# A change to a kernel

A Trainium2 kernel in Tile. Each change is traced through the code before it is run; then its result is given, and at the end why.

## The inputs

From the reference program:

~~~python
kernel_name = 'mk_adaln_ffn_d1_seqx_r2_fff9f0'
~~~

The reference program's inputs, by name, type and shape:

~~~text
x: float32 [4, 1024, 512]
cond_256: float32 [4, 128]
L0_cond_q_right: float32 [4, 128]
L0_cond_spectral_gate: float32 [1, 1, 1, 128]
L0_ffn_gate_w: float32 [8, 512]
L0_ffn_fc1_w: float32 [8, 2048, 512]
L0_ffn_fc1_b: float32 [8, 1, 2048]
L0_ffn_fc2_w: float32 [8, 2048, 512]
L0_ffn_fc2_b: float32 [8, 1, 512]
~~~

## The kernel

This version passes the check below.

~~~python
from contextlib import ExitStack
import concourse.bass as bass
import concourse.tile as tile
from concourse import mybir
from concourse.masks import make_identity, make_upper_triangular
from concourse._compat import with_exitstack
F32 = mybir.dt.float32
BF16 = mybir.dt.bfloat16
I32 = mybir.dt.int32
AF = mybir.ActivationFunctionType
ALU = mybir.AluOpType
AX = mybir.AxisListType
PSUM = bass.MemoryType.PSUM
P = 128
D = 512
NJ = 4
E = 8
K = 2
H = 2048
N = 4096
NT = N // P
CAP = K * (N // E)
NS = E * CAP // P
HALF = 512
PER = HALF // P
NG = 4
HG = H // NG
HB = HG // 2
NHC = H // P
DB = D // 2
EPS = 1e-8
SIGN_L = ((1, -1, -1, -1), (1, 1, -1, 1), (1, 1, 1, -1), (1, -1, 1, 1))
SIGN_R = ((1, 1, 1, 1), (-1, 1, -1, 1), (-1, 1, 1, -1), (-1, -1, 1, 1))
@with_exitstack
def kernel_body(
    ctx: ExitStack,
    tc: tile.TileContext,
    x: bass.AP,
    xt: bass.AP,
    quat: bass.AP,
    gw: bass.AP,
    b1: bass.AP,
    w1: bass.AP,
    w2: bass.AP,
    b2: bass.AP,
    out: bass.AP,
):
    nc = tc.nc
    V = nc.vector
    const = ctx.enter_context(tc.tile_pool(name="const", bufs=1))
    wpool = ctx.enter_context(tc.tile_pool(name="wpool", bufs=2))
    wsum = ctx.enter_context(tc.tile_pool(name="wsum", bufs=1))
    dram = ctx.enter_context(tc.tile_pool(name="dram", bufs=1, space=bass.MemoryType.DRAM))
    choice = dram.tile([N, 4], F32, name="choice")
    q_sb = const.tile([P, 9], F32, name="q_sb")
    gw_sb = const.tile([P, NJ, E], F32, name="gw_sb")
    b1_sb = const.tile([P, E, NHC], F32, name="b1_sb")
    nc.scalar.dma_start(q_sb, quat)
    nc.scalar.dma_start(gw_sb, gw)
    nc.scalar.dma_start(b1_sb, b1)
    ident = const.tile([P, P], F32, name="ident")
    make_identity(nc, ident)
    M = const.tile([P, NJ, NJ], F32, name="M")
    slot_tok = const.tile([P, NS], I32, name="slot_tok")
    slot_add = const.tile([P, NS], I32, name="slot_add")
    def load_w1(k):
        e, g = divmod(k, NG)
        w = wpool.tile([P, 2, 2, 2, HB], F32, tag="w1", name=f"w1_{k}")
        nc.sync.dma_start(w, w1[e, g])
        return w
    def load_w2(k):
        e, g = divmod(k, NG)
        w = wpool.tile([P, 2, 2, D], F32, tag="w2", name=f"w2_{k}")
        nc.sync.dma_start(
            w, w2[e, g * HG : (g + 1) * HG, :].rearrange("(a c p) d -> p a c d", p=P, c=2)
        )
        return w
    def sums(pool, tag, k, shape, b11, b12, b21, b22, minus=False):
        t = [pool.tile(shape, F32, tag=f"{tag}{i}", name=f"{tag}{i}_{k}") for i in range(4)]
        G = nc.gpsimd
        steps = [
            lambda: G.tensor_tensor(t[0], b12, b11, ALU.subtract),
            lambda: G.tensor_tensor(t[1], b22, t[0], ALU.subtract),
            lambda: G.tensor_tensor(t[2], *((b12, b22) if minus else (b22, b12)), ALU.subtract),
            lambda: G.tensor_tensor(t[3], b21, t[1], ALU.subtract),
        ]
        return [b11, b21, b22, t[3], t[0], t[1], t[2]], steps
    def left1(k, w):
        s = [wsum.tile([P, 2, HB], F32, tag=f"s{i}", name=f"s{i}_{k}") for i in range(4)]
        G = nc.gpsimd
        steps = [
            lambda: G.tensor_tensor(s[0], w[:, 1, 0], w[:, 1, 1], ALU.add),
            lambda: G.tensor_tensor(s[1], s[0], w[:, 0, 0], ALU.subtract),
            lambda: G.tensor_tensor(s[2], w[:, 0, 0], w[:, 1, 0], ALU.subtract),
            lambda: G.tensor_tensor(s[3], w[:, 0, 1], s[1], ALU.subtract),
        ]
        return [w[:, 0, 0], w[:, 0, 1], s[3], w[:, 1, 1], s[0], s[1], s[2]], steps
    def right2(k, w):
        return sums(
            wsum,
            "t",
            k,
            [P, 2, DB],
            w[:, 0, :, :DB],
            w[:, 0, :, DB:],
            w[:, 1, :, :DB],
            w[:, 1, :, DB:],
            minus=True,
        )
    with ExitStack() as rctx:
        rp = rctx.enter_context(tc.tile_pool(name="rp", bufs=1))
        xp = rctx.enter_context(tc.tile_pool(name="xp", bufs=3))
        oh = rctx.enter_context(tc.tile_pool(name="oh", bufs=2))
        rps = rctx.enter_context(tc.tile_pool(name="rps", bufs=1, space=PSUM))
        upper = rp.tile([P, P], BF16, name="upper")
        make_upper_triangular(nc, upper, 1.0, diag=False)
        ones = rp.tile([P, P], BF16, name="ones")
        nc.gpsimd.memset(ones, 1.0)
        def iota(shape, pattern, base, mult, name):
            i = rp.tile(shape, I32, name=name + "_i")
            nc.gpsimd.iota(i, pattern=pattern, base=base, channel_multiplier=mult)
            f = rp.tile(shape, F32, name=name)
            V.tensor_copy(f, i)
            return f
        lane = iota([P, P], [[1, P]], 0, 0, "lane")
        part = iota([P, 1], [[1, 1]], 0, 1, "part")
        rev = iota([P, E], [[-1, E]], E, 0, "rev")
        blk0 = iota([P, E], [[CAP // P, E]], 0, 0, "blk0")
        tno = iota([P, K, NT], [[0, K], [1, NT]], 0, 0, "tno")
        place = iota([P, CAP // P], [[P, CAP // P]], 0, 1, "place")
        qs = q_sb[:, 0:8].rearrange("p (s c) -> p s c", s=2)
        sq = rp.tile([P, 2, NJ], F32, name="sq")
        V.tensor_tensor(sq, qs, qs, ALU.mult)
        ss = rp.tile([P, 2], F32, name="ss")
        V.tensor_reduce(ss, sq, AX.X, ALU.add)
        V.tensor_scalar(ss, ss, EPS, None, ALU.add)
        rt = rp.tile([P, 2], F32, name="rt")
        nc.scalar.activation(rt, ss, AF.Sqrt)
        rr = rp.tile([P, 2], F32, name="rr")
        V.reciprocal(rr, rt)
        rt2 = rp.tile([P, 2], F32, name="rt2")
        V.tensor_tensor(rt2, ss, rr, ALU.mult)
        V.tensor_tensor(rt2, rt2, rt, ALU.add)
        V.tensor_scalar(rt2, rt2, 0.5, None, ALU.mult)
        V.reciprocal(rr, rt2)
        qn = rp.tile([P, 2, NJ], F32, name="qn")
        V.tensor_tensor(qn, qs, rr.unsqueeze(2).to_broadcast([P, 2, NJ]), ALU.mult)
        L = rp.tile([P, NJ, NJ], F32, name="L")
        R = rp.tile([P, NJ, NJ], F32, name="R")
        for i in range(NJ):
            for k in range(NJ):
                c = i ^ k
                V.tensor_scalar(
                    L[:, i, k : k + 1], qn[:, 0, c : c + 1], float(SIGN_L[i][k]), None, ALU.mult
                )
                V.tensor_scalar(
                    R[:, i, k : k + 1],
                    qn[:, 1, c : c + 1],
                    q_sb[:, 8:9],
                    float(SIGN_R[i][k]),
                    ALU.mult,
                    ALU.mult,
                )
        for k in range(NJ):
            left = L[:, :, k : k + 1].to_broadcast([P, NJ, NJ])
            right = R[:, k : k + 1, :].to_broadcast([P, NJ, NJ])
            if k == 0:
                V.tensor_tensor(M, left, right, ALU.mult)
            else:
                t = rp.tile([P, NJ, NJ], F32, tag="mt", name=f"mt{k}")
                V.tensor_tensor(t, left, right, ALU.mult)
                V.tensor_tensor(M, M, t, ALU.add)
        G = rp.tile([P, NJ, E], F32, name="G")
        for i in range(NJ):
            left = M[:, i, :].unsqueeze(2).to_broadcast([P, NJ, E])
            right = gw_sb[:, i : i + 1, :].to_broadcast([P, NJ, E])
            if i == 0:
                V.tensor_tensor(G, left, right, ALU.mult)
            else:
                t = rp.tile([P, NJ, E], F32, tag="gt", name=f"gt{i}")
                V.tensor_tensor(t, left, right, ALU.mult)
                V.tensor_tensor(G, G, t, ALU.add)
        lg_ps = rps.tile([P, NT, E], F32, name="lg_ps")
        per = 512 // P
        for b in range(N // 512):
            xb = xp.tile([P, NJ, 512], F32, tag="xb", name=f"xb{b}")
            nc.sync.dma_start(xb, xt[b])
            for tt in range(per):
                for j in range(NJ):
                    nc.tensor.matmul(
                        lg_ps[:, b * per + tt, :],
                        lhsT=xb[:, j, tt * P : (tt + 1) * P],
                        rhs=G[:, j, :],
                        start=(j == 0),
                        stop=(j == NJ - 1),
                    )
        w1_next, w2_next = load_w1(0), load_w2(0)
        left_next, steps = left1(0, w1_next)
        right_next, more = right2(0, w2_next)
        for f in [*steps, *more]:
            f()
        nc.sync.dma_start(out, x)
        TE = [P, NT, E]
        def over_e(a):
            return a.unsqueeze(2).to_broadcast(TE)
        mx = rp.tile([P, NT], F32, name="mx")
        V.tensor_reduce(mx, lg_ps, AX.X, ALU.max)
        sc = rp.tile(TE, F32, name="sc")
        V.tensor_tensor(sc, lg_ps, over_e(mx), ALU.subtract)
        nc.scalar.activation(sc, sc, AF.Exp)
        sm = rp.tile([P, NT], F32, name="sm")
        V.tensor_reduce(sm, sc, AX.X, ALU.add)
        V.reciprocal(sm, sm)
        V.tensor_tensor(sc, sc, over_e(sm), ALU.mult)
        mask = rp.tile([P, K, NT, E], BF16, name="mask")
        picked = rp.tile([P, NT, 4], F32, name="picked")
        top = rp.tile([P, K, NT], F32, name="top")
        revb = rev.unsqueeze(1).to_broadcast(TE)
        for j in range(K):
            V.tensor_reduce(top[:, j, :], sc, AX.X, ALU.max)
            eq = rp.tile(TE, F32, tag="eq", name=f"eq{j}")
            V.tensor_tensor(eq, sc, over_e(top[:, j, :]), ALU.is_equal)
            V.tensor_tensor(eq, eq, revb, ALU.mult)
            first = rp.tile([P, NT], F32, tag="first", name=f"first{j}")
            V.tensor_reduce(first, eq, AX.X, ALU.max)
            V.tensor_tensor(mask[:, j], revb, over_e(first), ALU.is_equal)
            nc.gpsimd.tensor_copy(picked[:, :, 2 + j], first)
            if j == 0:
                V.scalar_tensor_tensor(
                    sc.rearrange("p t e -> p (t e)"),
                    mask[:, j].rearrange("p t e -> p (t e)"),
                    -2.0,
                    sc.rearrange("p t e -> p (t e)"),
                    ALU.mult,
                    ALU.add,
                )
        den = rp.tile([P, NT], F32, name="den")
        V.tensor_tensor(den, top[:, 0, :], top[:, 1, :], ALU.add)
        V.reciprocal(den, den)
        for j in range(K):
            nc.gpsimd.tensor_tensor(picked[:, :, j], top[:, j, :], den, ALU.mult)
        nc.gpsimd.dma_start(choice.rearrange("(t p) c -> p t c", p=P), picked)
        KT = K * NT
        mask_f = mask.rearrange("p k t e -> p (k t e)")
        pre_ps = rps.tile([P, KT, E], F32, name="pre_ps")
        tot_ps = rps.tile([P, KT, E], F32, name="tot_ps")
        nc.tensor.matmul(
            tot_ps.rearrange("p n e -> p (n e)"), lhsT=ones, rhs=mask_f, start=True, stop=True
        )
        nc.tensor.matmul(
            pre_ps.rearrange("p n e -> p (n e)"), lhsT=upper, rhs=mask_f, start=True, stop=True
        )
        cum = rp.tile([P, KT, E], F32, tag="cum", bufs=2, name="cum0")
        V.memset(cum[:, 0:1, :], 0.0)
        V.tensor_copy(cum[:, 1:, :], tot_ps[:, : KT - 1, :])
        s = 1
        while s < KT:
            nxt = rp.tile([P, KT, E], F32, tag="cum", bufs=2, name=f"cum{s}")
            V.tensor_copy(nxt[:, :s, :], cum[:, :s, :])
            V.tensor_tensor(nxt[:, s:, :], cum[:, s:, :], cum[:, : KT - s, :], ALU.add)
            cum = nxt
            s *= 2
        count = rp.tile([P, E], F32, name="count")
        V.tensor_tensor(count, cum[:, KT - 1, :], tot_ps[:, KT - 1, :], ALU.add)
        rank = rp.tile([P, KT, E], F32, name="rank")
        V.tensor_tensor(rank, cum, pre_ps, ALU.add)
        mask_n = mask.rearrange("p k t e -> p (k t) e")
        V.tensor_tensor(rank, rank, mask_n, ALU.mult)
        loc = rp.tile([P, KT], F32, name="loc")
        V.tensor_reduce(loc, rank, AX.X, ALU.add)
        V.tensor_tensor(
            rank, mask_n, blk0.unsqueeze(1).to_broadcast([P, KT, E]), ALU.mult
        )
        hi = rp.tile([P, KT], F32, name="hi")
        V.tensor_reduce(hi, rank, AX.X, ALU.add)
        valid = rp.tile([P, KT], F32, name="valid")
        V.tensor_scalar(valid, loc, float(CAP), None, ALU.is_lt)
        loc_i = rp.tile([P, KT], I32, name="loc_i")
        V.tensor_copy(loc_i, loc)
        V.tensor_scalar(loc_i, loc_i, P - 1, None, ALU.bitwise_and)
        lo = rp.tile([P, KT], F32, name="lo")
        V.tensor_copy(lo, loc_i)
        up = rp.tile([P, KT], F32, name="up")
        V.tensor_tensor(up, loc, lo, ALU.subtract)
        V.scalar_tensor_tensor(hi, up, 1.0 / P, hi, ALU.mult, ALU.add)
        V.tensor_scalar(up, valid, -1000.0, 1000.0, ALU.mult, ALU.add)
        V.tensor_tensor(hi, hi, up, ALU.add)
        tok_ps = rps.tile([P, 2, NS], F32, name="tok_ps")
        CH = 16
        tno_f = tno.rearrange("p k t -> p (k t)")
        for c in range(KT // CH):
            cs = slice(c * CH, (c + 1) * CH)
            A = oh.tile([P, CH, P], BF16, tag="A", name=f"A{c}")
            V.tensor_tensor(
                A,
                lane.unsqueeze(1).to_broadcast([P, CH, P]),
                lo[:, cs].unsqueeze(2).to_broadcast([P, CH, P]),
                ALU.is_equal,
            )
            B = oh.tile([P, CH, NS], BF16, tag="B", name=f"B{c}")
            V.tensor_tensor(
                B,
                lane[:, :NS].unsqueeze(1).to_broadcast([P, CH, NS]),
                hi[:, cs].unsqueeze(2).to_broadcast([P, CH, NS]),
                ALU.is_equal,
            )
            W = oh.tile([P, CH, 2, NS], BF16, tag="W", name=f"W{c}")
            V.tensor_scalar(W[:, :, 0, :], B, part, None, ALU.mult)
            V.tensor_tensor(
                W[:, :, 1, :],
                B,
                tno_f[:, cs].unsqueeze(2).to_broadcast([P, CH, NS]),
                ALU.mult,
            )
            for i in range(CH):
                n = c * CH + i
                nc.tensor.matmul(
                    tok_ps.rearrange("p a s -> p (a s)"),
                    lhsT=A[:, i, :],
                    rhs=W[:, i].rearrange("p a s -> p (a s)"),
                    start=(n == 0),
                    stop=(n == KT - 1),
                )
        tok = rp.tile([P, 2, NS], F32, name="tok")
        V.tensor_copy(tok, tok_ps)
        tokf = rp.tile([P, NS], F32, name="tokf")
        V.scalar_tensor_tensor(tokf, tok[:, 1, :], float(P), tok[:, 0, :], ALU.mult, ALU.add)
        V.tensor_scalar(tokf, tokf, float(N - 1), None, ALU.min)
        V.tensor_copy(slot_tok, tokf)
        SE = [P, E, CAP // P]
        empty = rp.tile(SE, F32, name="empty")
        V.tensor_tensor(
            empty,
            place.unsqueeze(1).to_broadcast(SE),
            count.unsqueeze(2).to_broadcast(SE),
            ALU.is_ge,
        )
        use = rp.tile([P, NS], F32, name="use")
        V.scalar_tensor_tensor(
            use, empty.rearrange("p e s -> p (e s)"), float(N), tokf, ALU.mult, ALU.add
        )
        V.tensor_copy(slot_add, use)
    hp = ctx.enter_context(tc.tile_pool(name="hp", bufs=2))
    up = ctx.enter_context(tc.tile_pool(name="up", bufs=2))
    rp2 = ctx.enter_context(tc.tile_pool(name="rp2", bufs=1))
    vp = ctx.enter_context(tc.tile_pool(name="vp", bufs=3))
    xdp = ctx.enter_context(tc.tile_pool(name="xdp", bufs=2))
    xtp = ctx.enter_context(tc.tile_pool(name="xtp", bufs=1))
    xgp = ctx.enter_context(tc.tile_pool(name="xgp", bufs=4))
    op = ctx.enter_context(tc.tile_pool(name="op", bufs=2))
    ap = ctx.enter_context(tc.tile_pool(name="ap", bufs=1))
    sp = ctx.enter_context(tc.tile_pool(name="sp", bufs=2))
    ps_x = ctx.enter_context(tc.tile_pool(name="ps_x", bufs=1, space=PSUM))
    ps_1 = ctx.enter_context(tc.tile_pool(name="ps_1", bufs=2, space=PSUM))
    ps_2 = ctx.enter_context(tc.tile_pool(name="ps_2", bufs=3, space=PSUM))
    SLOTS = CAP // P
    NK = E * NG
    LAG = 2
    def gather(e, tiles, src, tag):
        out_tiles = []
        for st in tiles:
            t = xgp.tile([P, D], F32, tag=tag, name=f"{tag}_{e}_{st}")
            s = e * SLOTS + st
            nc.gpsimd.indirect_dma_start(
                out=t,
                out_offset=None,
                in_=src,
                in_offset=bass.IndirectOffsetOnAxis(ap=slot_tok[:, s : s + 1], axis=0),
            )
            out_tiles.append(t)
        return out_tiles
    def weights(e):
        c = sp.tile([P, SLOTS, 4], F32, tag="c", name=f"c_{e}")
        for st in range(SLOTS):
            s = e * SLOTS + st
            nc.gpsimd.indirect_dma_start(
                out=c[:, st, :],
                out_offset=None,
                in_=choice,
                in_offset=bass.IndirectOffsetOnAxis(ap=slot_tok[:, s : s + 1], axis=0),
            )
        mine = sp.tile([P, SLOTS, K], F32, tag="mine", name=f"mine_{e}")
        V.tensor_scalar(mine, c[:, :, K:], float(E - e), None, ALU.is_equal)
        V.tensor_tensor(mine, mine, c[:, :, :K], ALU.mult)
        w = sp.tile([P, SLOTS], F32, tag="w", name=f"w_{e}")
        V.tensor_reduce(w, mine, AX.X, ALU.add)
        return w
    class Slots:
        def __init__(self, e):
            self.e = e
            self.a = xdp.tile([P, NJ, HALF], F32, tag="xa", name=f"xa_{e}")
            self.c = xtp.tile([P, 2, HALF], F32, tag="xc", name=f"xc_{e}")
            self.b = xdp.tile([P, 2, HALF], F32, tag="xb", name=f"xb_{e}")
            self.xg = {}
        def gather(self, half):
            self.xg[half] = gather(
                self.e, range(half * PER, (half + 1) * PER), x, "xg"
            )
        def of(self, half, i):
            return self.a[:, i] if half == 0 else (self.c[:, i] if i < 2 else self.b[:, i - 2])
        def transposed(self, half, j, pool, tag):
            t = pool.tile([P, HALF], F32, tag=tag, name=f"xps_{self.e}_{half}_{j}")
            for st in range(PER):
                nc.tensor.transpose(
                    t[:, st * P : (st + 1) * P],
                    self.xg[half][st][:, j * P : (j + 1) * P],
                    ident,
                )
            return t
        def add(self, half, i, j, t):
            to = self.of(half, i)
            if j == 0:
                nc.scalar.activation(to, t, AF.Copy, scale=M[:, i, 0:1])
            else:
                V.scalar_tensor_tensor(to, t, M[:, i, j : j + 1], to, ALU.mult, ALU.add)
        def factors(self):
            return sums(
                xtp,
                "x",
                self.e,
                [P, 2, HALF],
                self.a[:, :2],
                self.c,
                self.a[:, 2:],
                self.b,
            )
    background = []
    def turn():
        if background:
            background.pop(0)()
    def product1(out, m, factors, n, first):
        for c in range(2):
            nc.tensor.matmul(
                out[:, m],
                lhsT=factors[0][n][:, c, m * P : (m + 1) * P],
                rhs=factors[1][n][:, c, :],
                start=first and c == 0,
                stop=c == 1,
                skip_group_check=True,
            )
    def product2(out, st0, factors, n, first):
        for m in range(2):
            for c in range(2):
                nc.tensor.matmul(
                    out[:, m],
                    lhsT=factors[0][n][:, c, (st0 + m) * P : (st0 + m + 1) * P],
                    rhs=factors[1][n][:, c, :],
                    start=first and m == 0 and c == 0,
                    stop=c == 1,
                    skip_group_check=True,
                )
    hidden = {}
    def layer1(k, factors):
        e, g = divmod(k, NG)
        lo, hi = (b1_sb[:, e, g * 4 + 2 * a : g * 4 + 2 * a + 2] for a in range(2))
        a = ps_1.tile([P, 2, HALF], F32, tag="p1", name=f"a1_{k}")
        b = ps_1.tile([P, 2, HALF], F32, tag="p1", name=f"b1_{k}")
        def new(pool, tag, name=None):
            return pool.tile([P, 2, HALF], F32, tag=tag, name=f"{name or tag}_{k}")
        def biased(to, m, bias, func=AF.Identity):
            nc.scalar.activation(to[:, m], a[:, m], func, bias=bias[:, m : m + 1])
        h11, h21, h22 = (new(hp, t) for t in ("h11", "h21", "h22"))
        s1, s2, s3, s4 = (new(hp, t) for t in ("hs1", "hs2", "hs3", "hs4"))
        hidden[k] = [h11, h21, s4, h22, s1, s2, s3]
        u1 = new(up, "u", "u1")
        for m in range(2):
            product1(a, m, factors, 0, True)
            biased(u1, m, lo)
            yield
        for m in range(2):
            product1(b, m, factors, 1, True)
            if m == 1:
                V.tensor_tensor(h11, b, u1, ALU.add)
                nc.scalar.activation(h11, h11, AF.Relu)
            yield
        u2 = new(up, "u", "u2")
        for m in range(2):
            product1(a, m, factors, 5, False)
            biased(u2, m, lo)
            yield
        for m in range(2):
            product1(b, m, factors, 4, True)
            yield
        u3 = new(up, "u", "u3")
        for m in range(2):
            product1(a, m, factors, 6, False)
            biased(u3, m, hi)
            if m == 1:
                V.tensor_tensor(h22, b, u3, ALU.add)
                nc.scalar.activation(h22, h22, AF.Relu)
            yield
        for m in range(2):
            product1(a, m, factors, 3, False)
            biased(h21, m, hi, AF.Relu)
            yield
        r12 = new(rp2, "r12")
        for m in range(2):
            product1(b, m, factors, 2, False)
            if m == 1:
                V.tensor_tensor(r12, b, u2, ALU.add)
                background[:0] = [
                    lambda: V.scalar_tensor_tensor(s1, r12, 0.0, h22, ALU.max, ALU.add),
                    lambda: V.tensor_tensor(s2, s1, h11, ALU.subtract),
                    lambda: V.scalar_tensor_tensor(s3, r12, 0.0, h11, ALU.max, ALU.subtract),
                    lambda: V.tensor_tensor(s4, h21, s2, ALU.subtract),
                ]
            yield
    def first_layers():
        xs = Slots(0)
        xs.gather(0)
        for j in range(NJ):
            t = xs.transposed(0, j, ps_2, "p2")
            for i in range(NJ):
                xs.add(0, i, j, t)
        xs.gather(1)
        xf, fill = xs.factors()
        left_f, w1_t, w2_t = left_next, None, None
        nxt = None
        for k in range(NK):
            e, g = divmod(k, NG)
            if k + 1 < NK:
                w1_t, w2_t = load_w1(k + 1), load_w2(k + 1)
                left_n, steps = left1(k + 1, w1_t)
                loaded[k + 1] = w2_t
            else:
                left_n, steps = None, []
            if g == 0 and e + 1 < E:
                nxt = Slots(e + 1)
            if g == NG - 1 and e + 1 < E:
                xf_n, fill_n = nxt.factors()
                steps = [f for pair in zip(steps, fill_n) for f in pair]
                per = 2
            else:
                per = 1
            for i, _ in enumerate(layer1(k, (left_f, xf))):
                if k == 0 and i in (0, 1, 2, 3):
                    t = xs.transposed(1, i, ps_2, "p2")
                    for c in range(NJ):
                        xs.add(1, c, i, t)
                    if i == 3:
                        for f in fill:
                            f()
                if e + 1 < E and g < 2 and k > 0 or k == 0 and i > 5:
                    half = g
                    if i == (6 if k == 0 else 0):
                        nxt.gather(half)
                    if i in (6, 8, 10, 12):
                        j = (i - 6) // 2
                        while background:
                            turn()
                        t = nxt.transposed(half, j, ps_x, "xps")
                        if j == 0:
                            for c in range(NJ):
                                nxt.add(half, c, j, t)
                        else:
                            background.extend(
                                lambda n=nxt, c=c, j=j, t=t, half=half: n.add(half, c, j, t)
                                for c in range(NJ)
                            )
                if i in (7, 8, 9, 13):
                    for f in steps[:per]:
                        f()
                    steps = steps[per:]
                yield
            left_f = left_n
            if g == NG - 1 and e + 1 < E:
                xf = xf_n
    loaded = {}
    rights = {0: right_next}
    def second_layers():
        state = {}
        def start(k, st0):
            e, g = divmod(k, NG)
            if g == 0 and st0 == 0:
                state["acc"] = ap.tile([P, SLOTS, D], F32, tag="acc", name=f"acc_{e}")
                b2_sb = op.tile([P, D], F32, tag="b2", bufs=1, name=f"b2_{e}")
                nc.gpsimd.dma_start(b2_sb, b2[e : e + 1, :].to_broadcast([P, D]))
                state["before"] = b2_sb.unsqueeze(1).to_broadcast([P, SLOTS, D])
            if g == 1 and st0 == 0:
                state["before"] = state["acc"]
            a = ps_2.tile([P, 2, DB], F32, tag="p2", name=f"a2_{k}_{st0}")
            v1 = vp.tile([P, 2, DB], F32, tag="v", name=f"v1_{k}_{st0}")
            product2(a, st0, (hidden[k], rights[k]), 0, True)
            V.tensor_tensor(v1, a, state["before"][:, st0 : st0 + 2, :DB], ALU.add)
            return a, v1
        units = [(k, st0) for k in range(NK) for st0 in range(0, PER, 2)]
        a, v1 = start(0, 0)
        yield
        for n, (k, st0) in enumerate(units):
            e, g = divmod(k, NG)
            acc, before = state["acc"], state["before"]
            factors = (hidden[k], rights[k])
            top, low = slice(st0, st0 + 2), slice(PER + st0, PER + st0 + 2)
            o11, o12 = acc[:, top, :DB], acc[:, top, DB:]
            o21, o22 = acc[:, low, :DB], acc[:, low, DB:]
            i12, i21, i22 = before[:, top, DB:], before[:, low, :DB], before[:, low, DB:]
            b = ps_2.tile([P, 2, DB], F32, tag="p2", name=f"b2_{k}_{st0}")
            product2(b, st0, factors, 1, True)
            V.tensor_tensor(o11, b, v1, ALU.add)
            yield
            v2 = vp.tile([P, 2, DB], F32, tag="v", name=f"v2_{k}_{st0}")
            product2(a, st0, factors, 5, False)
            V.tensor_tensor(v2, a, i12, ALU.add)
            yield
            product2(b, st0, factors, 4, True)
            yield
            v3 = vp.tile([P, 2, DB], F32, tag="v", name=f"v3_{k}_{st0}")
            product2(a, st0, factors, 6, False)
            V.tensor_tensor(v3, a, i22, ALU.add)
            V.tensor_tensor(o22, b, v3, ALU.add)
            yield
            last_of_group = st0 + 2 == PER
            if last_of_group and k + 1 < NK:
                rights[k + 1], more = right2(k + 1, loaded[k + 1])
                for f in more[:3]:
                    f()
            if n + 1 < len(units):
                ahead = start(*units[n + 1])
                yield
            product2(a, st0, factors, 3, False)
            V.tensor_tensor(o21, a, i21, ALU.add)
            yield
            product2(b, st0, factors, 2, False)
            V.tensor_tensor(o12, b, v2, ALU.add)
            if last_of_group and k + 1 < NK:
                more[3]()
            if g == NG - 1:
                if st0 == 0:
                    state["w"] = weights(e)
                tiles = (st0, st0 + 1, PER + st0, PER + st0 + 1)
                rows = gather(e, tiles, out, "xo")
                for st, xo in zip(tiles, rows):
                    s = e * SLOTS + st
                    o_sb = op.tile([P, D], F32, tag="o", name=f"o_{e}_{st}")
                    V.scalar_tensor_tensor(
                        o_sb, acc[:, st, :], state["w"][:, st : st + 1], xo, ALU.mult, ALU.add
                    )
                    nc.gpsimd.indirect_dma_start(
                        out=out,
                        out_offset=bass.IndirectOffsetOnAxis(ap=slot_add[:, s : s + 1], axis=0),
                        in_=o_sb,
                        in_offset=None,
                        bounds_check=N - 1,
                        oob_is_err=False,
                    )
            yield
            if n + 1 < len(units):
                a, v1 = ahead
    with tc.manual_schedule():
        first, second = first_layers(), second_layers()
        for _ in range(14 + LAG):
            next(first)
            turn()
        going = True
        while going:
            going = False
            for gen in (first, second):
                if next(gen, "end") != "end":
                    going = True
                turn()
def kernel(**inputs):
    import numpy as np
    import concourse.bacc as bacc
    from concourse.bass_utils import run_bass_kernel_spmd
    a = {k: np.asarray(v) for k, v in inputs.items()}
    x = np.ascontiguousarray(a["x"]).reshape(N, D)
    quat = np.concatenate(
        [
            a["cond_256"].T,
            a["L0_cond_q_right"].T,
            a["L0_cond_spectral_gate"].reshape(1, P).T,
        ],
        axis=1,
    )
    laid = {
        "x": x,
        "xt": x.reshape(N // 512, 512, NJ, P).transpose(0, 3, 2, 1),
        "quat": quat,
        "gw": a["L0_ffn_gate_w"].reshape(E, NJ, P).transpose(2, 1, 0),
        "b1": a["L0_ffn_fc1_b"].reshape(E, NHC, P).transpose(2, 0, 1),
        "w1": a["L0_ffn_fc1_w"].reshape(E, NG, 2, HB, 2, 2, P).transpose(0, 1, 6, 2, 4, 5, 3),
        "w2": a["L0_ffn_fc2_w"],
        "b2": a["L0_ffn_fc2_b"].reshape(E, D),
    }
    nc = bacc.Bacc("TRN2", target_bir_lowering=False, num_devices=1)
    arrays, args = {}, []
    for name, v in laid.items():
        v = np.ascontiguousarray(v)
        arrays[f"in_{name}_dram"] = v
        args.append(
            nc.dram_tensor(
                f"in_{name}_dram", v.shape, mybir.dt.from_np(v.dtype), kind="ExternalInput"
            ).ap()
        )
    args.append(nc.dram_tensor("out_0_dram", (N, D), F32, kind="ExternalOutput").ap())
    with tile.TileContext(nc) as tc:
        kernel_body(tc, *args)
    r = run_bass_kernel_spmd(nc, [arrays], core_ids=[0])
    return r.results[0]["out_0_dram"].reshape(4, 1024, D)
~~~

## The check

Each version is built for the chip and then run in the instruction-level simulator with its race detector on. The run must end, and the outputs must be finite and agree with the reference within bounds. A version can fail by a data race, a semaphore race, a deadlock, NaN or inf, wrong values, a read of memory that it has not written, or a refusal by the build. The simulator fills memory that was never written with NaN and refuses most reads of bytes that still belong to an earlier tile. Tile gives a tile its slot at its first write; tiles of one tag take their slots in the order in which the code first writes them, while other ready work may be reordered; a deadlock over slots is found when the kernel is built.

## Change 1, to the kernel above

~~~diff
--- before.py
+++ after.py
@@ -346,7 +346,7 @@
     vp = ctx.enter_context(tc.tile_pool(name="vp", bufs=3))
     xdp = ctx.enter_context(tc.tile_pool(name="xdp", bufs=2))
     xtp = ctx.enter_context(tc.tile_pool(name="xtp", bufs=1))
-    xgp = ctx.enter_context(tc.tile_pool(name="xgp", bufs=4))
+    xgp = ctx.enter_context(tc.tile_pool(name="xgp", bufs=8))
     op = ctx.enter_context(tc.tile_pool(name="op", bufs=2))
     ap = ctx.enter_context(tc.tile_pool(name="ap", bufs=1))
     sp = ctx.enter_context(tc.tile_pool(name="sp", bufs=2))
@@ -356,35 +356,51 @@
     SLOTS = CAP // P
     NK = E * NG
     LAG = 2
-    def gather(e, tiles, src, tag):
-        out_tiles = []
-        for st in tiles:
-            t = xgp.tile([P, D], F32, tag=tag, name=f"{tag}_{e}_{st}")
-            s = e * SLOTS + st
+    def gather(e, st, src):
+        t = xgp.tile([P, D], F32, tag="rows", name=f"rows_{e}_{st}")
+        s = e * SLOTS + st
+        nc.gpsimd.indirect_dma_start(
+            out=t,
+            out_offset=None,
+            in_=src,
+            in_offset=bass.IndirectOffsetOnAxis(ap=slot_tok[:, s : s + 1], axis=0),
+        )
+        return t
+    class Rows:
+        def __init__(self, e):
+            self.e = e
+            self.c = sp.tile([P, SLOTS, 4], F32, tag="c", name=f"c_{e}")
+            self.w = sp.tile([P, SLOTS], F32, tag="w", name=f"w_{e}")
+            self.rows = [None] * SLOTS
+        def gather_choice(self, st):
+            s = self.e * SLOTS + st
             nc.gpsimd.indirect_dma_start(
-                out=t,
-                out_offset=None,
-                in_=src,
-                in_offset=bass.IndirectOffsetOnAxis(ap=slot_tok[:, s : s + 1], axis=0),
-            )
-            out_tiles.append(t)
-        return out_tiles
-    def weights(e):
-        c = sp.tile([P, SLOTS, 4], F32, tag="c", name=f"c_{e}")
-        for st in range(SLOTS):
-            s = e * SLOTS + st
-            nc.gpsimd.indirect_dma_start(
-                out=c[:, st, :],
+                out=self.c[:, st, :],
                 out_offset=None,
                 in_=choice,
                 in_offset=bass.IndirectOffsetOnAxis(ap=slot_tok[:, s : s + 1], axis=0),
             )
-        mine = sp.tile([P, SLOTS, K], F32, tag="mine", name=f"mine_{e}")
-        V.tensor_scalar(mine, c[:, :, K:], float(E - e), None, ALU.is_equal)
-        V.tensor_tensor(mine, mine, c[:, :, :K], ALU.mult)
-        w = sp.tile([P, SLOTS], F32, tag="w", name=f"w_{e}")
-        V.tensor_reduce(w, mine, AX.X, ALU.add)
-        return w
+        def gather_rows(self, st):
+            self.rows[st] = gather(self.e, st, out)
+        def weights(self):
+            mine = sp.tile([P, SLOTS, K], F32, tag="mine", name=f"mine_{self.e}")
+            V.tensor_scalar(mine, self.c[:, :, K:], float(E - self.e), None, ALU.is_equal)
+            V.tensor_tensor(mine, mine, self.c[:, :, :K], ALU.mult)
+            V.tensor_reduce(self.w, mine, AX.X, ALU.add)
+        def store(self, st, acc):
+            s = self.e * SLOTS + st
+            o_sb = op.tile([P, D], F32, tag="o", name=f"o_{self.e}_{st}")
+            V.scalar_tensor_tensor(
+                o_sb, acc, self.w[:, st : st + 1], self.rows[st], ALU.mult, ALU.add
+            )
+            nc.gpsimd.indirect_dma_start(
+                out=out,
+                out_offset=bass.IndirectOffsetOnAxis(ap=slot_add[:, s : s + 1], axis=0),
+                in_=o_sb,
+                in_offset=None,
+                bounds_check=N - 1,
+                oob_is_err=False,
+            )
     class Slots:
         def __init__(self, e):
             self.e = e
@@ -393,9 +409,7 @@
             self.b = xdp.tile([P, 2, HALF], F32, tag="xb", name=f"xb_{e}")
             self.xg = {}
         def gather(self, half):
-            self.xg[half] = gather(
-                self.e, range(half * PER, (half + 1) * PER), x, "xg"
-            )
+            self.xg[half] = [gather(self.e, st, x) for st in range(half * PER, (half + 1) * PER)]
         def of(self, half, i):
             return self.a[:, i] if half == 0 else (self.c[:, i] if i < 2 else self.b[:, i - 2])
         def transposed(self, half, j, pool, tag):
@@ -425,9 +439,12 @@
                 self.b,
             )
     background = []
+    fetches = []
     def turn():
         if background:
             background.pop(0)()
+        if fetches:
+            fetches.pop(0)()
     def product1(out, m, factors, n, first):
         for c in range(2):
             nc.tensor.matmul(
@@ -540,9 +557,9 @@
                     if i == 3:
                         for f in fill:
                             f()
-                if e + 1 < E and g < 2 and k > 0 or k == 0 and i > 5:
-                    half = g
-                    if i == (6 if k == 0 else 0):
+                if e + 1 < E and g in (1, 2):
+                    half = g - 1
+                    if i == 0:
                         nxt.gather(half)
                     if i in (6, 8, 10, 12):
                         j = (i - 6) // 2
@@ -568,29 +585,40 @@
     loaded = {}
     rights = {0: right_next}
     def second_layers():
-        state = {}
+        accs, biases, rows = {}, {}, {}
+        def load_b2(e):
+            b2_sb = op.tile([P, D], F32, tag="b2", bufs=1, name=f"b2_{e}")
+            nc.gpsimd.dma_start(b2_sb, b2[e : e + 1, :].to_broadcast([P, D]))
+            biases[e] = b2_sb.unsqueeze(1).to_broadcast([P, 4, D])
+        load_b2(0)
         def start(k, st0):
             e, g = divmod(k, NG)
-            if g == 0 and st0 == 0:
-                state["acc"] = ap.tile([P, SLOTS, D], F32, tag="acc", name=f"acc_{e}")
-                b2_sb = op.tile([P, D], F32, tag="b2", bufs=1, name=f"b2_{e}")
-                nc.gpsimd.dma_start(b2_sb, b2[e : e + 1, :].to_broadcast([P, D]))
-                state["before"] = b2_sb.unsqueeze(1).to_broadcast([P, SLOTS, D])
-            if g == 1 and st0 == 0:
-                state["before"] = state["acc"]
+            before = biases[e] if g == 0 else accs[st0]
             a = ps_2.tile([P, 2, DB], F32, tag="p2", name=f"a2_{k}_{st0}")
             v1 = vp.tile([P, 2, DB], F32, tag="v", name=f"v1_{k}_{st0}")
             product2(a, st0, (hidden[k], rights[k]), 0, True)
-            V.tensor_tensor(v1, a, state["before"][:, st0 : st0 + 2, :DB], ALU.add)
+            V.tensor_tensor(v1, a, before[:, :2, :DB], ALU.add)
             return a, v1
         units = [(k, st0) for k in range(NK) for st0 in range(0, PER, 2)]
         a, v1 = start(0, 0)
         yield
         for n, (k, st0) in enumerate(units):
             e, g = divmod(k, NG)
-            acc, before = state["acc"], state["before"]
+            if g == 0:
+                before = biases[e]
+                acc = accs[st0] = ap.tile([P, 4, D], F32, tag=f"acc{st0}", name=f"acc{st0}_{e}")
+            else:
+                before = acc = accs[st0]
             factors = (hidden[k], rights[k])
-            top, low = slice(st0, st0 + 2), slice(PER + st0, PER + st0 + 2)
+            if g == NG - 2 and st0 == 0:
+                r = rows[e] = Rows(e)
+                fetches.extend(lambda st=st, r=r: r.gather_choice(st) for st in range(SLOTS))
+                fetches.extend(lambda st=st, r=r: r.gather_rows(st) for st in range(SLOTS))
+                if e + 1 < E:
+                    fetches.append(lambda e=e: load_b2(e + 1))
+            if g == NG - 1 and st0 == 0:
+                background.append(rows[e].weights)
+            top, low = slice(0, 2), slice(2, 4)
             o11, o12 = acc[:, top, :DB], acc[:, top, DB:]
             o21, o22 = acc[:, low, :DB], acc[:, low, DB:]
             i12, i21, i22 = before[:, top, DB:], before[:, low, :DB], before[:, low, DB:]
@@ -625,23 +653,9 @@
             if last_of_group and k + 1 < NK:
                 more[3]()
             if g == NG - 1:
-                if st0 == 0:
-                    state["w"] = weights(e)
-                tiles = (st0, st0 + 1, PER + st0, PER + st0 + 1)
-                rows = gather(e, tiles, out, "xo")
-                for st, xo in zip(tiles, rows):
-                    s = e * SLOTS + st
-                    o_sb = op.tile([P, D], F32, tag="o", name=f"o_{e}_{st}")
-                    V.scalar_tensor_tensor(
-                        o_sb, acc[:, st, :], state["w"][:, st : st + 1], xo, ALU.mult, ALU.add
-                    )
-                    nc.gpsimd.indirect_dma_start(
-                        out=out,
-                        out_offset=bass.IndirectOffsetOnAxis(ap=slot_add[:, s : s + 1], axis=0),
-                        in_=o_sb,
-                        in_offset=None,
-                        bounds_check=N - 1,
-                        oob_is_err=False,
+                for i, st in enumerate((st0, st0 + 1, PER + st0, PER + st0 + 1)):
+                    background.append(
+                        lambda st=st, r=rows[e], a=acc[:, i, :]: r.store(st, a)
                     )
             yield
             if n + 1 < len(units):
@@ -658,6 +672,8 @@
                 if next(gen, "end") != "end":
                     going = True
                 turn()
+        while background:
+            turn()
 def kernel(**inputs):
     import numpy as np
     import concourse.bacc as bacc
~~~

### Trace

1. The diff, hunk by hunk.
 - `xgp` goes from 4 to 8 buffers. Tags "xg" and "xo" become the one tag "rows".
 - `gather` handles one tile. `weights` becomes class `Rows`, with tiles c, w, mine and o, indirect reads of `choice` and `out`, and a scatter to `out`.
 - A second queue, `fetches`, is popped in `turn`.
 - Gathers of x for the next expert move from g 0,1 to g 1,2.
 - `acc` splits into tags acc0 and acc2. b2 is loaded ahead.
 - Weights and stores go through `background`, with a drain at the end.

2. Space and shapes. SLOTS = 1024/128 = 8. The old xgp held 2 tags x 4 x 2048 B = 16 KiB, and the new one holds 8 x 2048 B = 16 KiB. The old acc was 8 x 2 KiB, and the new one is 2 x 4 x 2 KiB. There is no growth. `top = slice(0, 2)` and `low = slice(2, 4)` fit [P, 4, D], and `biases[e]` broadcasts to 4. Store index i = 0..3 maps to st0, st0+1, 4+st0, 5+st0, matching top and low.

3. Clock. Layer 1 yields 14 times per k, and each unit of layer 2 yields 7 times. `first` is 16 steps ahead. In loop trip t, `first` is at k = (t+16)//14, i = (t+16)%14. `second` runs unit (k,0) at trips 14k+1..14k+7 and unit (k,2) at 14k+8..14k+14. Each trip has two turns, one after each generator.

4. Are hidden sums ready in time? The r12 items enter at the front, `background[:0]`, at i = 13, which is trip 14k-3. Two pop there and two at 14k-2. Layer 2 needs s2 (factor 5) at 14k+2. Items already queued cannot delay them.

5. Are the fetches done before use? Expert 0: they are queued at k = 2, trip 29, with 8 choices, 8 rows and one b2. One pops at trip 29, then two per trip, so all 17 are out by trip 37. `rows[e].weights` is queued at trip 43. `start(4, 0)` runs in unit (3,2), trip 54, and reads `biases[1]`, so b2 is written first. b2_0 was last read in g = 0, so its single slot is free at trip 37. Expert 0's own b2 is loaded before `start(0, 0)`.

6. Is w written before the stores? At trip 43 `first` is at k = 4, i = 3. Leftovers from g = 2 (4 adds at i = 12, 4 r12 items at i = 13) drained long before, and g = 0 queues no adds. Weights pop at trip 43. The first stores are appended at 14·3+7 = 49. All eight choice columns were written by then.

7. Could a store read an acc slot already given to the next expert? The unit (3,0) stores are appended at trip 49: one pops there, two at 50 and the fourth at 51. acc0 for expert 1 is first written at trip 57. The unit (3,2) stores are appended at trip 56: one pops at 56, two at 57 and one at 58. acc2 for expert 1 is first written at trip 64. The lambdas bind `a=acc[:, i, :]` at append, so a new dictionary entry does not redirect them. Both halves are safe.

8. Does prefetching rows of `out` lose a contribution? Expert e gathers all eight tiles before any of its own scatters. The second pick excludes the first (`mask` times -2.0), so a token occurs once per expert. An empty slot may gather some row, but `slot_add` is at least N there and the scatter is dropped by `bounds_check=N - 1`. Against the previous expert: its last store pops at trip 58, while expert 1's row gathers start after trip 14·6+1 = 85. Program order is therefore scatter, then gather, and the tracked accesses to `out` make that a wait. The Trainium skill's DMA page says two DMAs on one queue are not ordered and need the completion wait; Tile generates that wait from the recorded dependence.

9. Slots of "rows". Expert 0's x gathers take 8, and their transposes end at k = 0, i = 3. The next expert's halves are gathered at k = 1, i = 0 and k = 2, i = 0, with transposes ending at k = 2, i = 12, trip 24. Row gathers from trip 33 on find all eight released. Then `nxt.gather(0)` for expert 2 comes at k = 5, i = 0, trip 54. Rows 0,1,4,5 were read by the stores at trips 49..51, while rows 2,3,6,7 are read only at 56..58. Does the gather need a slot whose reader is issued later? It takes four tiles, and four slots are free. Allocation is from a free pool, not fixed rotation, so the released ones serve. The fit is exact. `nxt.gather(1)` at trip 68 comes after the rest are released.

10. Next-expert x in g 1,2. `half = g - 1` gives 0 and 1, and `nxt` exists from g = 0. The j = 3 adds of half 1 are queued at g = 2, i = 12: two pop there, then the r12 four go first, and all are out by g = 3, i = 1. `fill_n` starts at g = 3, i = 7, so xa, xb and xc are complete. The single ps_x buffer is protected by `while background: turn()` before each transpose. xc's old reader was the previous expert's fill, already issued.

11. The k = 0 path no longer gathers nxt. At k = 0, half 1 of expert 0 still goes through ps_2 at i = 0..3. Nothing else relied on the removed branch.

12. Name `rows_{e}_{st}` is given to both an x tile and an out tile. They are separate tile objects, and the tag carries the slot sharing. Tiles named by a loop variable repeat names in the same way.

13. End. The last segment appends 4 stores and one pops. The closing trip pops two more, and `while background` pops the last, inside the manual schedule. `fetches` for expert 7 emptied earlier. No store is lost.

14. Operand legality. Stores read SBUF acc, w and rows on Vector and write SBUF o. In the changed code GpSimd only issues DMAs on SBUF and DRAM. PSUM tiles are unchanged.

15. Weighing. No fault was found. The riskiest access is `nxt.gather(0)` at g = 1, with exactly four free slots; it is closed by the st0 = 0 stores appended three lines before the unit's `yield` and popped by trip 51. A pass is expected, with slot choice and the repeated name as the residue.

Verdict before the run: it passes the check (chance of passing: 85 in 100).

### Result

The version passed the check. It also gave the right result on a Trainium2 chip.

## Why change 1 passed

A near version deadlocked:

~~~text
DeadlockException: Deadlock detected!
Tile acc_1_1637 (needed by I-1683, InstTensorTensor from kernel.py::622) is waiting for a slot of tag 'acc' of pool 'ap' (bufs=1); all of that tag's slots are held by acc_0_822.
Tile w2_6_1594 (needed by I-1595, InstDMACopy from kernel.py::74) is waiting for a slot of tag 'w2' of pool 'wpool' (bufs=2); all of that tag's slots are held by w2_4_1183, w2_5_1409.
If the tiles on a line above must be live at the same time, raise bufs= for their tag or give some of them another tag.
  line 705, in kernel: with tile.TileContext(nc) as tc:
~~~

From that version to this one (the hunks that bear on the fault; one other is left out):

~~~diff
--- before.py
+++ after.py
@@ -586,18 +586,17 @@
     rights = {0: right_next}
     def second_layers():
-        state = {}
+        accs, biases, rows = {}, {}, {}
+        def load_b2(e):
+            b2_sb = op.tile([P, D], F32, tag="b2", bufs=1, name=f"b2_{e}")
+            nc.gpsimd.dma_start(b2_sb, b2[e : e + 1, :].to_broadcast([P, D]))
+            biases[e] = b2_sb.unsqueeze(1).to_broadcast([P, 4, D])
+        load_b2(0)
         def start(k, st0):
             e, g = divmod(k, NG)
-            if g == 0 and st0 == 0:
-                state["acc"] = ap.tile([P, SLOTS, D], F32, tag="acc", name=f"acc_{e}")
-                b2_sb = op.tile([P, D], F32, tag="b2", bufs=1, name=f"b2_{e}")
-                nc.gpsimd.dma_start(b2_sb, b2[e : e + 1, :].to_broadcast([P, D]))
-                state["before"] = b2_sb.unsqueeze(1).to_broadcast([P, SLOTS, D])
-            if g == 1 and st0 == 0:
-                state["before"] = state["acc"]
+            before = biases[e] if g == 0 else accs[st0]
             a = ps_2.tile([P, 2, DB], F32, tag="p2", name=f"a2_{k}_{st0}")
             v1 = vp.tile([P, 2, DB], F32, tag="v", name=f"v1_{k}_{st0}")
             product2(a, st0, (hidden[k], rights[k]), 0, True)
-            V.tensor_tensor(v1, a, state["before"][:, st0 : st0 + 2, :DB], ALU.add)
+            V.tensor_tensor(v1, a, before[:, :2, :DB], ALU.add)
             return a, v1
         units = [(k, st0) for k in range(NK) for st0 in range(0, PER, 2)]
@@ -606,13 +605,19 @@
         for n, (k, st0) in enumerate(units):
             e, g = divmod(k, NG)
-            acc, before = state["acc"], state["before"]
+            if g == 0:
+                before = biases[e]
+                acc = accs[st0] = ap.tile([P, 4, D], F32, tag=f"acc{st0}", name=f"acc{st0}_{e}")
+            else:
+                before = acc = accs[st0]
             factors = (hidden[k], rights[k])
             if g == NG - 2 and st0 == 0:
-                r = state["rows"] = Rows(e)
+                r = rows[e] = Rows(e)
                 fetches.extend(lambda st=st, r=r: r.gather_choice(st) for st in range(SLOTS))
                 fetches.extend(lambda st=st, r=r: r.gather_rows(st) for st in range(SLOTS))
+                if e + 1 < E:
+                    fetches.append(lambda e=e: load_b2(e + 1))
             if g == NG - 1 and st0 == 0:
-                background.append(state["rows"].weights)
-            top, low = slice(st0, st0 + 2), slice(PER + st0, PER + st0 + 2)
+                background.append(rows[e].weights)
+            top, low = slice(0, 2), slice(2, 4)
             o11, o12 = acc[:, top, :DB], acc[:, top, DB:]
             o21, o22 = acc[:, low, :DB], acc[:, low, DB:]
@@ -649,6 +654,8 @@
                 more[3]()
             if g == NG - 1:
-                for st in (st0, st0 + 1, PER + st0, PER + st0 + 1):
-                    background.append(lambda st=st, r=state["rows"], acc=acc: r.store(st, acc))
+                for i, st in enumerate((st0, st0 + 1, PER + st0, PER + st0 + 1)):
+                    background.append(
+                        lambda st=st, r=rows[e], a=acc[:, i, :]: r.store(st, a)
+                    )
             yield
             if n + 1 < len(units):
~~~

The place most likely to break is the single-buffered accumulator, because the stores that read it now wait in `background`.

With the first trip of the final loop as 0, unit (3,2) appends its four stores at trip 56. One is issued there and one in the first turn of trip 57. Then unit (4,0) writes `V.tensor_tensor(o11, b, v1, ALU.add)`, and the other two stores are issued only after it.

The near version had one `tag="acc"` tile for all eight slot tiles. That write therefore needed the slot that the two later stores still had to read. The message says so: acc_1_1637, needed by I-1683, waits for a slot held by acc_0_822. I-1683 is likely that `o11` add. The w2_6 line is likely a consequence, as the stalled second layer no longer releases w2 tiles.

The passing version gives each half its own tag, `tag=f"acc{st0}"`. acc0 is rewritten at trip 57, after its last store at trip 51. acc2 is rewritten at trip 64, after its last store at trip 58. `a=acc[:, i, :]` binds the right tile at append.

The rule comes from the message and the code: under `tc.manual_schedule()`, a tile's slot must not depend on a reader issued after its first write on the same engine.

The trace in hindsight. The forecast was right. Step 7 decided it: it asked whether a store could outlive its accumulator and closed both halves with trips 51 before 57 and 58 before 64, which recount correctly. Step 15 ranks the exact fit of "rows" slots as riskiest; that fit holds, but the near run failed at acc.

Step 12 is false: "Tiles named by a loop variable repeat names in the same way". The loop tiles of the earlier kernel carry distinct indices in their names, such as `name=f"{tag}_{e}_{st}"` with tags "xg" and "xo"; the shared `rows_{e}_{st}` is new. Step 3 is also slightly off: the last unit yields six times, not seven, because `if n + 1 < len(units)` skips the yield after `ahead`; no count above depends on it. The pass settles that the repeated name is accepted, and that four free "rows" slots suffice for `nxt.gather(0)`.

To carry over. When stores are deferred into a queue under a manual schedule, count for each single-buffered tile whether its last queued reader is issued before the next tile's first write; splitting the tile by unit can supply that gap.
